# A change to a kernel

A Trainium2 kernel in raw Bass. Each change is traced through the code before it is run; then its result is given, and at the end why.

## The inputs

From the reference program:

~~~python
kernel_name = 'mk_decoder_preln_d1_seqx_r4_0e5453'
~~~

The reference program's inputs, by name, type and shape:

~~~text
x: float32 [8, 512, 256]
ctx_1024: float32 [8, 512, 256]
L0_attn_W_A: float32 [16, 256]
L0_attn_W_V: float32 [256, 256]
L0_attn_W_O: float32 [256, 256]
L0_attn_b_O: float32 [256]
L0_xattn_WK: float32 [256, 256]
L0_xattn_WV: float32 [256, 256]
L0_xattn_WQ: float32 [256, 256]
L0_ffn_router_w: float32 [256, 16]
L0_ffn_wg_r: float32 [16, 256, 64]
L0_ffn_wu_r: float32 [16, 256, 64]
L0_ffn_wd_r: float32 [16, 64, 256]
L0_ffn_wg_s: float32 [2, 256, 128]
L0_ffn_wu_s: float32 [2, 256, 128]
L0_ffn_wd_s: float32 [2, 128, 256]
~~~

## The kernel

This version passes the check below. Parts that the changes do not touch are left out, as marked.

~~~python
from contextlib import ExitStack
import concourse.bass as bass
from concourse import mybir
P = 128
ALU = mybir.AluOpType
ACT = mybir.ActivationFunctionType
AX = mybir.AxisListType
F32 = mybir.dt.float32
F16 = mybir.dt.float16
BF16 = mybir.dt.bfloat16
U32 = mybir.dt.uint32
I32 = mybir.dt.int32
B, S, E = 8, 512, 256
H, D = 16, 16
NE, MR = 16, 64
C = S // P
K2 = E // P
NSH = 2
PAIRS = NE * MR // P
MID = NSH + PAIRS
# ... lines 21 to 25 left out
WARM = 48
X_H = 256.0
X_W = 64.0
X_Z = 4096.0
X_V = 16.0
X_MIX = 64.0
# ... lines 32 to 38 left out
SCORE = ["z", "g0", "g1", "g2", "s0", "s1", "g3", "s2", "g4", "s3", "g5", "g6", "g7", "g8", "g9", "none"]
ROWS = ["empty", "v0", "v2", "u0", "o0", "o2", "u1", "u2", "u3", "u4", "u5", "u6", "u7", "u8", "u9", "none"]
AHEAD = 3
# ... lines 42 to 48 left out
    def __init__(self, sem, per_round, before=0):
        self.sem, self.per_round, self.before = sem, per_round, before
    def at(self, n, count):
        return n * self.per_round + (count + self.before)
class Banks:
# ... lines 54 to 69 left out
    def reach(self, eng, signal, it, use=None):
        key = (id(eng), signal is self.ready)
        at = self.reached.get(key, 0)
# ... lines 73 to 80 left out
    def take(self, dve, it, use):
        self.reach(dve, self.taken, it, use)
# ... lines 83 to 85 left out
def three_passes(pe, out, stationary, moving, start, stop, **kw):
    pe.matmul(out, stationary[0], moving[0], start=start, stop=False, **kw)
    pe.matmul(out, stationary[0], moving[1], start=False, stop=False, **kw)
    return pe.matmul(out, stationary[1], moving[0], start=False, stop=stop, **kw)
def decoder_layer(nc, x, xr, ctxT, wa, wv, wo, bo, wq, wk, wvx, rw, gu_s, wd_s, gu_r, wd_r, out):
    with ExitStack() as ctx:
# ... lines 92 to 97 left out
        def sig(name, per_batch, before=0):
            return Signal(sem(name), per_batch, before)
# ... lines 100 to 111 left out
        ident16 = sb("ident16", [P, P], BF16)
        future = sb("future", [P, P], BF16)
# ... lines 114 to 129 left out
        toep = sb("toep", [P, 2, H, S], F16)
        val = sb("val", [P, 2, C, E], F16)
        cT_in = sb("cT_in", [P, K2, S])
        cT = sb("cT", [P, 2, K2, S], F16)
        mix = sb("mix", [P, K2, 2, C, P], F16)
# ... lines 135 to 139 left out
        h2 = sb("h2", [P, C, E])
# ... lines 141 to 193 left out
        LATE_PIECES = 2
        pieces = [(n, slice(None), slice(None)) for n in range(names.index("gu_r"))]
# ... lines 196 to 200 left out
        staged, at = {}, 0
# ... lines 202 to 224 left out
        score = Banks(SCORE, [bank(f"score{k}") for k in range(2)], sem("score_ready"), sem("score_taken"))
        rows = Banks(ROWS, [bank(f"rows{k}") for k in range(2)], sem("rows_ready"), sem("rows_taken"))
        wide = bank("wide", [P, 2, 512])
# ... lines 228 to 230 left out
        z_dram = nc.dram_tensor("z_scratch", [B, 2 * H, ZROW], F16, kind="Internal").ap()
# ... lines 232 to 273 left out
        h3T_hi = sig("h3T_hi", 2)
        z_maxed = sig("z_maxed", 2)
        z_exped = sig("z_exped", 1)
        z_summed = sig("z_summed", 1)
# ... lines 278 to 284 stand in the diff
        mix_split = sig("mix_split", 2)
        mixT_moved = [sig(f"mixT_moved{g}", 16) for g in range(K2)]
        row_max = sig("row_max", C)
        score_maxed = sig("score_maxed", C)
# ... lines 289 to 300 left out
        tanh_done = sig("tanh_done", MID)
        opened = sig("opened", PAIRS)
        gated_done = sig("gated_done", MID)
        mid_hi = sig("mid_hi", MID)
        mid_split = sig("mid_split", MID, MID)
        y_ready = sig("y_ready", 2)
        y_taken = sig("y_taken", 2, 4)
# ... lines 308 to 312 left out
        def parts(t, *index):
            return [t[(slice(None), a, *index)] for a in range(2)]
# ... lines 315 to 341 left out
        def _(sp):
            def load_x(b, turned_in=None):
# ... lines 344 to 351 left out
                some = slice(2, C) if first else slice(0, C)
                sp.dma_start(x_in[:, some], rows_of[:, some]).then_inc(x_loaded.sem, 16)
            def load_residual(b):
                if not isinstance(b, int) or b > 0:
                    sp.wait_ge(rows.taken.sem, rows.is_taken(b, "o2"))
                sp.dma_start(x_bo[:], x[b].rearrange("(c p) e -> p c e", p=P)).then_inc(xb_loaded.sem, 16)
            def move_mix(b):
                for g in range(K2):
                    hold(sp, mix_split, mix_split.at(b - 1, g + 1))
                    sp.dma_start(mixT_by_k[:, g].rearrange("p a (c s) -> p (a c) s", s=P),
                                 mix[:, g].rearrange("p a c e -> p (a c e)"), transpose=True).then_inc(mixT_moved[g].sem, 16)
            def move_h1(b):
                sp.wait_ge(rows.ready.sem, rows.is_ready(b - 1, "v2"))
# ... lines 365 to 392 left out
            def finish(it, b):
                spread_comb(it, b)
                for g in range(2):
                    sp.wait_ge(y_taken.sem, y_taken.at(b, g + 1))
# ... lines 397 to 419 left out
            def iteration(it, f, m, d, n, c=None):
# ... lines 421 to 438 left out
                    load_residual(it)
                if f:
                    sp.wait_ge(z_stored.sem, z_stored.at(it, 16))
# ... lines 442 to 448 stand in the diff
                            src = z_dram[it, a * H:(a + 1) * H, PAD - P + 1:ZROW][heads]
                            skewed = bass.AP(src.tensor, src.offset, [[1, P], [ZROW, heads.stop - heads.start], [1, S]])
                            sp.dma_start(toep[:, a, heads], skewed).then_inc(
# ... lines 452 to 467 left out
                if c is not None:
# ... lines 469 to 475 left out
                if d:
                    sp.wait_ge(y_taken.sem, y_taken.at(it - 2, 2))
# ... lines 478 to 480 left out
            sp.wait_ge(w_lo, len(pieces) - LATE_PIECES)
# ... lines 482 to 484 left out
        def _(pool):
            pool.memset(zeros16[:], 0.0).then_inc(const_made, 1)
            pool.memset(ident[:], 0.0).then_inc(const_made, 1)
            pool.memset(future[:], 0.0).then_inc(const_made, 1)
# ... lines 489 to 493 left out
            pool.affine_select(out=future[:], in_=future[:], compare_op=ALU.is_ge, fill=NEG, base=0,
# ... lines 495 to 497 left out
            pool.tensor_copy(ident16[:], ident[:]).then_inc(const_made, 1)
            pool.sem_inc(x_kept.sem, 1)
            pool.sem_inc(mid_split.sem, MID)
            def reciprocal_deviation(b, n, half=0):
                some = slice(2 * half, 2 * half + 2) if n == 2 else slice(0, C)
                hold(pool, aggr_done[n], aggr_done[n].at(b, half + 1))
                pool.tensor_scalar(var_eps[n][:, some], mean_var[n][:, some, 1], EPS, X_H ** -2, ALU.add,
                                   ALU.mult).then_inc(eps_added[n].sem, 1)
# ... lines 506 to 508 left out
            def make_shift(b):
                pool.tensor_scalar(minus_mean[:, 2:C], mean_var[1][:, 2:C, 0], -1.0, None,
                                   ALU.mult).then_inc(mean_turned.sem, 1)
                pool.wait_ge(mean_turned.sem, mean_turned.at(b, 1))
                pool.wait_ge(rstd_done[1].sem, rstd_done[1].at(b, 1))
                pool.tensor_tensor(shift[:, 2:C], minus_mean[:, 2:C], rstd[1][:, 2:C], ALU.mult).then_inc(shift_made.sem, 1)
            def make_x_shift(b):
                pool.tensor_scalar(x_minus_mean[:], mean_var[0][:, :, 0], -1.0, None,
                                   ALU.mult).then_inc(x_mean_turned.sem, 1)
                pool.wait_ge(x_mean_turned.sem, x_mean_turned.at(b, 1))
                pool.wait_ge(rstd_done[0].sem, rstd_done[0].at(b, 1))
                pool.tensor_tensor(x_shift[:], x_minus_mean[:], rstd[0][:], ALU.mult).then_inc(x_shift_made.sem, 1)
# ... lines 521 to 569 left out
            for half in range(2):
                some = slice(2 * half, 2 * half + 2)
# ... lines 572 to 574 left out
                pool.tensor_scalar(var_eps[0][:, some], mean_var[0][:, some, 1], EPS, X_H ** -2, ALU.add,
                                   ALU.mult).then_inc(eps, 1)
                pool.wait_ge(eps, 1)
                pool.tensor_tensor(rstd[0][:, some], var_eps[0][:, some], minus_half[:, some],
# ... lines 579 to 581 left out
        def _(act):
            act.sem_inc(y_stored.sem, 16)
            def part_weights(some):
                for i in some:
                    n, k, at = pieces[i]
                    name, _, dst, _, _ = loads[n]
                    act.wait_ge(gu_r_loaded if name == "gu_r" and k.start == 1 else w_loaded[n], 16)
                    act.activation(dst[:, 0, k, at], staged[name][:, k, at], ACT.Copy, scale=X_W).then_inc(w_hi, 1)
            def part_product():
                for k in range(K2):
                    act.wait_ge(qk_product, k + 1)
                    act.activation(w_qk[:, 0, k], wide[:, k, 0:E], ACT.Copy,
                                   scale=X_QK / (X_W * X_W * 16)).then_inc(qk_hi, 1)
            def part_turned(it, b, dst, hi, use):
                for k in range(K2):
                    act.wait_ge(turned.ready.sem, turned.is_ready(it, f"{use}.{k}"))
                    act.activation(dst[:, 0, k], turned.bank(f"{use}.{k}")[:], ACT.Copy).then_inc(hi.sem, 1)
# ... lines 599 to 604 left out
            def part_h1(b):
# ... lines 606 to 608 left out
                act.activation(h1p[:, 0].rearrange("p k c e -> p c k e"), x_in[:].rearrange("p c (k e) -> p c k e", k=K2),
                               ACT.Copy).then_inc(h1p_hi.sem, 1)
            def normalise_last(b, it):
                act.wait_ge(shift_made.sem, shift_made.at(b, 1))
                act.wait_ge(turned.ready.sem, turned.was_ready(it, "h2.1"))
                for c in (2, 3):
                    last = act.activation(h2[:, c], x_res[:, c], ACT.Identity, bias=shift[:, c:c + 1],
# ... lines 616 to 627 stand in the diff
                act.activation(val[:, 0, c:c + 2].rearrange("p c e -> p (c e)"), rows.bank(f"v{c}")[:], ACT.Copy,
                               scale=X_V / (X_H * X_W)).then_inc(val_hi.sem, 1)
            def part_context_columns(n):
                act.wait_ge(c_loaded[n], 16)
                if n >= 2:
                    act.wait_ge(ctx_ready.sem, ctx_ready.at(n - 2, UNITS))
                for k in range(K2):
                    act.activation(cTs[n % 2][:, 0, k], cT_ins[n][:, k], ACT.Copy).then_inc(c_hi.sem, 1)
            def part_context(n, units):
                if n in SAME_PAIR and 0 in units:
                    act.wait_ge(ctx_stored[SAME_PAIR[n]], 32)
                for u in units:
                    act.wait_ge(ctx_ready.sem, ctx_ready.at(n, u + 1))
                    dst, scale = context_unit(n, u, 0)
                    act.activation(dst, wide[:, u % 2], ACT.Copy, scale=scale).then_inc(ctx_hi.sem, 1)
            def exp_scores(it, b, c):
                act.wait_ge(score_maxed.sem, score_maxed.at(b, c + 1))
                n = P * (c + 1)
                act.activation(prob[:, c % 2, 0:n], score.bank(f"s{c}")[:, 0:n], ACT.Exp, bias=s_bias[:, c:c + 1],
                               scale=1 / (X_Q * X_H), accum_out=s_sum[:, c:c + 1]).then_inc(prob_ready.sem, 1)
            def part_prob(it, b, c):
                act.wait_ge(turned.ready.sem, turned.is_ready(it, f"pt{c}"))
                n = P * (c + 1)
                act.activation(probT[:, 0, c % 2, 0:n], turned.bank(f"pt{c}")[:, 0:n], ACT.Copy,
                               scale=X_P).then_inc(probT_hi.sem, 1)
            def tanh(it, b, j, late=False):
                if not late or j < NSH:
                    act.wait_ge(mid_split.sem, mid_split.at(b, j + 1 - SLOTS))
                act.wait_ge(score.ready.sem, score.is_ready(it, f"g{j}"))
                act.activation(gate_slot(j, late), score.bank(f"g{j}")[:], ACT.Tanh,
                               scale=0.5 / (X_H * X_W)).then_inc(tanh_done.sem, 1)
            def part_mid(b, j, late=False):
                act.wait_ge(gated_done.sem, gated_done.at(b, j + 1))
                act.activation(mid_slot(j, 0, late), gate_slot(j, late), ACT.Copy).then_inc(mid_hi.sem, 1)
            def powers(b):
                act.wait_ge(shifted.sem, shifted.at(b, 2))
                act.activation(e2[:], e2_in[:], ACT.Exp).then_inc(l_exped.sem, 1)
                act.activation(l_exp[:], l_shift[:], ACT.Exp).then_inc(l_exped.sem, 1)
# ... lines 666 to 678 stand in the diff
                if not isinstance(b, int) or b > 0:
                    act.wait_ge(z_stored.sem, z_stored.at(b, 0))
                act.wait_ge(score.taken.sem, score.is_taken(b, "z"))
                act.activation(z_parts[:, 0], z_exp[:], ACT.Copy, scale=z_rsum[:]).then_inc(z_hi.sem, 1)
            def keep_x(b):
                act.wait_ge(h_ready[2].sem, h_ready[2].at(b, 2))
                act.wait_ge(y_stored.sem, y_stored.at(b, 0))
                act.activation(x_out[:], x_res[:], ACT.Copy).then_inc(x_kept.sem, 1)
            def z_powers(b):
                act.wait_ge(z_maxed.sem, z_maxed.at(b, 2))
                act.activation(z_exp[:], backwards(score.bank("z")[0:H, :]), ACT.Exp, bias=z_bias[:],
                               scale=D ** -0.5 / (X_H * X_W), accum_out=z_sum[:]).then_inc(z_exped.sem, 1)
            def iteration(it, f, m, d, n, c=None):
                first = f and m and not d
                if first:
                    part_context(1, (0, 1))
                    part_weights(range(MIDDLE, len(pieces) - LATE_PIECES - 2))
# ... lines 696 to 702 left out
                for g in range(K2):
                    if first:
                        take_first_mix(g)
                    elif m:
                        take_mix(it - 1, g)
                if first:
                    part_weights(range(len(pieces) - LATE_PIECES - 2, len(pieces) - LATE_PIECES))
                if f:
                    part_values(it, it, 0)
                if first:
                    part_context(1, (2,))
                    part_turned(it, it - 1, mixT, mixT_hi, "mix")
                    part_context_columns(2)
                if f:
                    part_values(it, it, 2)
# ... lines 718 to 742 left out
                if first:
                    act.wait_ge(w_lo, len(pieces) - LATE_PIECES)
# ... lines 745 to 782 left out
                if d and m:
                    act.wait_ge(rows.ready.sem, rows.is_ready(it, f"u{MID - 1}"))
# ... lines 785 to 805 left out
        def _(dve):
            turned.begin(dve, turned.taken, "h1.0")
            for banks in (score, rows):
# ... lines 809 to 811 left out
            dve.sem_inc(y_taken.sem, 4)
            def part_weights(some):
                for i in some:
                    n, k, at = pieces[i]
                    name, _, dst, _, _ = loads[n]
                    dve.wait_ge(w_hi, i + 1)
                    dve.scalar_tensor_tensor(dst[:, 1, k, at], staged[name][:, k, at], X_W, dst[:, 0, k, at],
                                             ALU.mult, ALU.subtract).then_inc(w_lo, 1)
            def part_product():
                for k in range(K2):
                    dve.wait_ge(qk_hi, k + 1)
                    dve.scalar_tensor_tensor(w_qk[:, 1, k], wide[:, k, 0:E], X_QK / (X_W * X_W * 16), w_qk[:, 0, k],
                                             ALU.mult, ALU.subtract).then_inc(qk_lo, 1)
# ... lines 825 to 834 left out
            def normalise(b, it, n, src, dst, half=0):
# ... lines 836 to 838 left out
                for c in range(2 * half, 2 * half + 2) if n else range(C):
                    last = dve.tensor_scalar(dst[:, c], src[:, c], mean_var[n][:, c, 0:1], rstd[n][:, c:c + 1],
                                             ALU.subtract, ALU.mult)
                    if c % 2:
                        last.then_inc(h_ready[n].sem, 1)
            def part_turned(it, b, dst, hi, use):
                for k in range(K2):
                    turned.take(dve, it, f"{use}.{k}")
                    dve.wait_ge(hi.sem, hi.at(b, k + 1))
                    dve.tensor_tensor(dst[:, 1, k], turned.bank(f"{use}.{k}")[:], dst[:, 0, k],
                                      ALU.subtract).then_inc(turned.taken.sem, 1)
            def part_h1(b):
                dve.wait_ge(h1p_hi.sem, h1p_hi.at(b - 3, 1))
# ... lines 852 to 861 stand in the diff
                dve.wait_ge(score.ready.sem, score.is_ready(b, "z"))
                dve.reduce_max(z_nmax[:], score.bank("z")[0:H, :], AX.X, negate=True).then_inc(z_maxed.sem, 1)
                dve.wait_ge(z_maxed.sem, z_maxed.at(b, 1))
                dve.tensor_scalar(z_bias[:], z_nmax[:], D ** -0.5 / (X_H * X_W), None,
                                  ALU.mult).then_inc(z_maxed.sem, 1)
            def part_values(it, b, c):
                rows.take(dve, it, f"v{c}")
                dve.wait_ge(val_hi.sem, val_hi.at(b, c // 2 + 1))
                dve.scalar_tensor_tensor(val[:, 1, c:c + 2].rearrange("p c e -> p (c e)"), rows.bank(f"v{c}")[:],
                                         X_V / (X_H * X_W), val[:, 0, c:c + 2].rearrange("p c e -> p (c e)"),
                                         ALU.mult, ALU.subtract).then_inc(rows.taken.sem, 1)
            def part_context(n, units):
                for u in units:
                    dve.wait_ge(ctx_hi.sem, ctx_hi.at(n, u + 1))
                    hi, scale = context_unit(n, u, 0)
                    lo, _ = context_unit(n, u, 1)
                    dve.scalar_tensor_tensor(lo, wide[:, u % 2], scale, hi, ALU.mult,
                                             ALU.subtract).then_inc(ctx_taken.sem, 1)
            def score_max(it, b, c):
                score.take(dve, it, f"s{c}")
                dve.wait_ge(score.ready.sem, score.is_ready(it, f"s{c}"))
                dve.reduce_max(s_nmax[:, c:c + 1], score.bank(f"s{c}")[:, 0:P * (c + 1)], AX.X,
                               negate=True).then_inc(row_max.sem, 1)
                dve.wait_ge(row_max.sem, row_max.at(b, c + 1))
                dve.tensor_scalar(s_bias[:, c:c + 1], s_nmax[:, c:c + 1], 1 / (X_Q * X_H), None,
                                  ALU.mult).then_inc(score_maxed.sem, 1)
            def score_sum(it, b, c):
                dve.wait_ge(prob_ready.sem, prob_ready.at(b, c + 1))
                dve.tensor_scalar(s_scaled[:, c:c + 1], s_sum[:, c:c + 1], X_P * X_VX, None,
                                  ALU.mult).then_inc(prob_scaled.sem, 1)
                dve.wait_ge(prob_scaled.sem, prob_scaled.at(b, c + 1))
                dve.reciprocal(s_rsum[:, c:c + 1], s_scaled[:, c:c + 1]).then_inc(score.taken.sem, 1)
            def part_prob(it, b, c):
                turned.take(dve, it, f"pt{c}")
                dve.wait_ge(probT_hi.sem, probT_hi.at(b, c + 1))
                n = P * (c + 1)
                dve.scalar_tensor_tensor(probT[:, 1, c % 2, 0:n], turned.bank(f"pt{c}")[:, 0:n], X_P,
                                         probT[:, 0, c % 2, 0:n], ALU.mult, ALU.subtract).then_inc(turned.taken.sem, 1)
            def attended(it, c):
                turned.take(dve, it, f"p{c}")
                dve.wait_ge(score.taken.sem, score.is_taken(it, f"s{c}"))
                dve.wait_ge(turned.ready.sem, turned.is_ready(it, f"p{c}"))
                dve.scalar_tensor_tensor(x_res[:, c], turned.bank(f"p{c}")[:, 0:E], s_rsum[:, c:c + 1], x_res[:, c],
                                         ALU.mult, ALU.add).then_inc(turned.taken.sem, 1)
            def open_gate(it, b, j, late=False):
                to = gate_slot(j, late)
                score.take(dve, it, f"g{j}")
                rows.take(dve, it, f"u{j}")
                dve.wait_ge(tanh_done.sem, tanh_done.at(b, j + 1))
                dve.scalar_tensor_tensor(to, to, 1.0, score.bank(f"g{j}")[:], ALU.add,
                                         ALU.mult).then_inc(score.taken.sem, 1)
                dve.wait_ge(score.taken.sem, score.is_taken(it, f"g{j}"))
                if j >= NSH and not late:
                    loaded = comb_loaded[2 * (j - NSH) // PAIRS]
                    dve.wait_ge(loaded.sem, loaded.at(b, 32))
                    dve.tensor_tensor(to, to, comb_rows[:, j - NSH], ALU.mult).then_inc(opened.sem, 1)
            def pass_gate(it, b, j, late=False):
# ... lines 919 to 921 left out
                dve.wait_ge(rows.ready.sem, rows.is_ready(it, f"u{j}"))
                dve.scalar_tensor_tensor(to, to, X_MID / (2 * (X_H * X_W) ** 2), rows.bank(f"u{j}")[:], ALU.mult,
                                         ALU.mult).then_inc(rows.taken.sem, 1)
                if j >= NSH and late:
                    return
                dve.wait_ge(rows.taken.sem, rows.is_taken(it, f"u{j}"))
                dve.sem_inc(gated_done.sem, 1)
            def weigh_gate(it, b, j):
                loaded = comb_loaded[2 * (j - NSH) // PAIRS]
                dve.wait_ge(loaded.sem, loaded.at(b, 32))
                dve.wait_ge(rows.taken.sem, rows.is_taken(it, f"u{j}"))
                to = gate_slot(j, True)
                dve.tensor_tensor(to, to, comb_rows[:, j - NSH], ALU.mult).then_inc(gated_done.sem, 1)
            def gate(it, b, j, late=False):
                open_gate(it, b, j, late)
                pass_gate(it, b, j, late)
            def add_y(b):
                dve.wait_ge(x_kept.sem, x_kept.at(b, 1))
                for g in range(2):
                    dve.wait_ge(y_ready.sem, y_ready.at(b, g + 1))
                    dve.scalar_tensor_tensor(
                        x_out[:, 2 * g:2 * g + 2], wide[:, g].rearrange("p (c e) -> p c e", c=2),
                        1 / (X_MID * X_W), x_out[:, 2 * g:2 * g + 2], ALU.mult, ALU.add).then_inc(y_taken.sem, 1)
            def finish(it, b):
                route(it, b)
                add_y(b - 1)
                gate(it, b, 0, late=True)
                score.take(dve, it, "g1")
# ... lines 950 to 962 stand in the diff
                                  1 / (X_H * X_W), None, ALU.mult).then_inc(turned.taken.sem, 1)
                hold(dve, turned.taken, turned.is_taken(it - 1, "logit"))
                turned.reach(dve, turned.taken, it - 1)
                turned.take(dve, it, "combT")
                for c in range(C):
                    last = dve.max(top[:, c], logit[:, c])
                last.then_inc(topped.sem, 1)
                hold(dve, topped, topped.at(b, 1))
# ... lines 971 to 976 stand in the diff
                dve.wait_ge(top_found.sem, top_found.at(b, 1))
                dve.tensor_copy(top_f[:], top_i[:, :, 0:2]).then_inc(weighed.sem, 1)
            def z_invert(b):
                dve.wait_ge(z_exped.sem, z_exped.at(b, 1))
                dve.tensor_scalar(z_scaled[:], z_sum[:], 1 / X_Z, None, ALU.mult).then_inc(z_summed.sem, 1)
                dve.wait_ge(z_summed.sem, z_summed.at(b, 1))
                dve.reciprocal(z_rsum[:], z_scaled[:]).then_inc(score.taken.sem, 1)
            def part_z(b):
                dve.wait_ge(z_hi.sem, z_hi.at(b, 1))
                dve.scalar_tensor_tensor(z_parts[:, 1], z_exp[:], z_rsum[:], z_parts[:, 0], ALU.mult,
                                         ALU.subtract).then_inc(z_split.sem, 1)
            def weigh(b):
                dve.wait_ge(l_exped.sem, l_exped.at(b, 2))
                dve.reduce_sum(l_sum[:], l_exp[:], AX.X).then_inc(weighed.sem, 1)
                dve.tensor_scalar(w_one[:], e2[:], 1.0, None, ALU.add).then_inc(weighed.sem, 1)
                dve.wait_ge(weighed.sem, weighed.at(b, 3))
                dve.scalar_tensor_tensor(w_den[:], l_sum[:], 1e-9, w_one[:], ALU.mult, ALU.add).then_inc(weighed.sem, 1)
# ... lines 994 to 996 left out
                dve.tensor_tensor(w_2[:], w_1[:], e2[:], ALU.mult).then_inc(weighed.sem, 1)
            def combine(b):
                dve.wait_ge(weighed.sem, weighed.at(b, 6))
                for c in range(C):
                    dve.tensor_scalar(comb1[:, c], expert_no[:], top_f[:, c, 0:1], w_1[:, c:c + 1],
                                      ALU.is_equal, ALU.mult)
                    last = dve.tensor_scalar(comb2[:, c], expert_no[:], top_f[:, c, 1:2], w_2[:, c:c + 1],
                                             ALU.is_equal, ALU.mult)
                last.then_inc(weighed.sem, 1)
                dve.wait_ge(weighed.sem, weighed.at(b, 7))
                dve.tensor_tensor(comb[:], comb1[:], comb2[:], ALU.add).then_inc(weighed.sem, 1)
            def take_comb(it):
                turned.take(dve, it, "combT")
                dve.wait_ge(turned.ready.sem, turned.is_ready(it, "combT"))
                dve.tensor_copy(combT[:], turned.bank("combT")[0:NE, :]).then_inc(turned.taken.sem, 1)
# ... lines 1012 to 1017 left out
            def iteration(it, f, m, d, n, c=None):
                first = f and m and not d
                if first:
                    part_context(1, (0, 1))
                    rows.take(dve, it, "v0")
                    part_weights(range(MIDDLE, len(pieces) - LATE_PIECES - 2))
                if f and d and c != 6:
                    z_invert(it)
# ... lines 1026 to 1049 stand in the diff
                if f:
                    part_values(it, it, 2)
                if first:
                    part_context(1, (3,))
                    rows.take(dve, it, "o0")
                    turned.take(dve, it, "h2.0")
                    z_max(it)
                if f and not m:
                    x_statistics(1)
                    part_context(0, (0, 1))
                    normalise(1, 0, 0, x_in, x_in)
# ... lines 1061 to 1069 stand in the diff
                    dve.wait_ge(x_biased.sem, x_biased.at(it - 1, 1))
                    dve.wait_ge(x_kept.sem, x_kept.at(it - 2, 1))
                    for k in range(0, C, 2):
                        rows.take(dve, it, f"o{k}")
                        dve.wait_ge(rows.ready.sem, rows.is_ready(it, f"o{k}"))
                        dve.scalar_tensor_tensor(x_res[:, k:k + 2],
                                                 rows.bank(f"o{k}")[:].rearrange("p (c e) -> p c e", c=2),
                                                 1 / (X_MIX * X_W), x_bo[:, k:k + 2], ALU.mult,
                                                 ALU.add).then_inc(rows.taken.sem, 1)
                        hold(dve, rows.taken, rows.is_taken(it, f"o{k}"))
                        last = statistics(1, x_res, range(k, k + 2))
                        if c is not None:
                            part_context(c, (k // 2,))
                    aggregate(it - 1, 1, last)
                if c is not None:
                    part_context(c, range(2, UNITS))
                if d:
                    gate(it, it - 2, 1)
                if first:
                    part_context(2, (0, 1))
                if m:
                    normalise(it - 1, it, 1, x_res, h2)
# ... lines 1092 to 1098 left out
                if m:
                    part_turned(it, it - 1, h2T, h2T_hi, "h2")
# ... lines 1101 to 1110 left out
                for j in range(AHEAD, MID):
                    at = j - AHEAD
# ... lines 1113 to 1199 left out
        def _(pe):
# ... lines 1201 to 1226 left out
            def project(it, use, src, w):
                rows.fill(pe, it, use)
                for c in range(2):
                    at = P * (int(use[-1]) + c)
                    for k in range(K2):
                        last = three_passes(pe, rows.bank(use)[:, E * c:E * c + E], parts(src, k, slice(at, at + P)),
                                            parts(w, k, slice(None)), start=(k == 0), stop=(k == K2 - 1))
                last.then_inc(rows.ready.sem, 1)
            def project_mix(it, first):
                for use in ("o0", "o2"):
                    rows.fill(pe, it, use)
                    for k in range(K2):
                        if use == "o0" and first:
                            pe.wait_ge(turned.taken.sem, turned.is_taken(it, f"mix.{k}"))
                        elif use == "o0":
                            pe.wait_ge(mixT_moved[k].sem, mixT_moved[k].at(it - 2, 16))
                        for c in range(2):
                            at = P * (int(use[-1]) + c)
                            last = three_passes(pe, rows.bank(use)[:, E * c:E * c + E], parts(mixT, k, slice(at, at + P)),
                                                parts(w_o, k, slice(None)), start=(k == 0 and c == 0), stop=(k == K2 - 1),
                                                skip_group_check=True)
                    last.then_inc(rows.ready.sem, 1)
            def context(n, units):
                if 0 in units:
                    pe.wait_ge(c_split.sem, c_split.at(n, K2))
                for u in units:
                    if ctx_taken.at(n, u - 1) > 0:
                        pe.wait_ge(ctx_taken.sem, ctx_taken.at(n, u - 1))
                    for c in range(2):
                        for k in range(K2):
                            if u < K2:
                                if c:
                                    continue
                                last = three_passes(pe, wide[:, u], parts(w_qk, k, slice(P * u, P * u + P)),
                                                    parts(cTs[n % 2], k, slice(None)), start=(k == 0),
                                                    stop=(k == K2 - 1))
                            else:
                                at = P * (2 * (u - K2) + c)
                                last = three_passes(pe, wide[:, u % 2, E * c:E * c + E],
                                                    parts(cTs[n % 2], k, slice(at, at + P)),
                                                    parts(w_vx, k, slice(None)), start=(k == 0), stop=(k == K2 - 1))
                    last.then_inc(ctx_ready.sem, 1)
            def logits(it):
                turned.fill(pe, it, "logit")
                pe.wait_ge(turned.taken.sem, turned.is_taken(it, "h3.1"))
                for q in range(C):
                    for k in range(K2):
                        last = three_passes(pe, turned.bank("logit")[:, NE * q:NE * q + NE],
                                            parts(h3T, k, slice(P * q, P * q + P)), parts(w_r, k, slice(None)),
                                            start=(k == 0), stop=(k == K2 - 1))
                last.then_inc(turned.ready.sem, 1)
                turned.reach(pe, turned.ready, it)
            def z_product(b):
                score.fill(pe, b, "z")
                for k in range(K2):
# ... lines 1282 to 1303 stand in the diff
                to = score.bank(f"s{c}")
                score.fill(pe, it, f"s{c}")
                for k in range(K2):
                    three_passes(pe, to[:, 0:n], parts(qT, k, slice(P * c, P * c + P)), parts(h2T, k, slice(0, n)),
                                 start=(k == 0), stop=False, skip_group_check=True)
                pe.matmul(to[:, n - P:n], ident16[:], future[:], start=False, stop=True,
                          skip_group_check=True).then_inc(score.ready.sem, 1)
# ... lines 1311 to 1317 left out
            def attend(it, c):
                turned.fill(pe, it, f"p{c}")
                pe.wait_ge(turned.taken.sem, turned.is_taken(it, f"pt{c}"))
                for t in range(c + 1):
                    last = three_passes(pe, turned.bank(f"p{c}")[:, 0:E], parts(probT, c % 2, slice(P * t, P * t + P)),
                                        parts(vx, t, slice(None)), start=(t == 0), stop=(t == c))
                last.then_inc(turned.ready.sem, 1)
            def gate_up(it, j, late=False, some=slice(None)):
                halves = ((0, score, f"g{j}"), (P, rows, f"u{j}"))
                for at, banks, use in halves[::-1] if j == AHEAD and not late else halves[some]:
                    banks.fill(pe, it, use)
                    for k in range(K2):
                        last = three_passes(pe, banks.bank(use)[:],
                                            parts(w_gu, k, slice(2 * P * j + at, 2 * P * j + at + P)),
                                            parts(h3T, k, slice(None)), start=(k == 0), stop=(k == K2 - 1))
                    last.then_inc(banks.ready.sem, 1)
# ... lines 1334 to 1339 left out
            def down(b, j, late=False):
                pe.wait_ge(mid_split.sem, mid_split.at(b, j + 1))
                halves = [mid_slot(j, a, late) for a in range(2)]
                for c in range(C):
                    last = three_passes(pe, wide[:, c // 2, E * (c % 2):E * (c % 2) + E],
                                        [half[:, P * c:P * c + P] for half in halves], parts(w_d, j, slice(None)),
                                        start=(j == 0 and c % 2 == 0), stop=(j == MID - 1), skip_group_check=True)
                    if j == MID - 1 and c % 2:
                        last.then_inc(y_ready.sem, 1)
            def finish(it, b):
                gate_up(it, 0, late=True)
                gate_up(it, 1, late=True)
                gate_up(it, 2, late=True)
                turn_comb(it)
                pe.wait_ge(y_taken.sem, y_taken.at(b, 0))
                down(b, 0, late=True)
                gate_up(it, 3, late=True)
                gate_up(it, 4, late=True)
# ... lines 1358 to 1370 stand in the diff
                if c == 6:
                    logits(it - 1)
                if f and m and (not d or c == 6):
                    pe.wait_ge(turned.taken.sem, turned.is_taken(it - 1, "h1.1"))
                    z_product(it)
                if c == 6:
                    project(it, "v0", h1T, w_v)
                if m:
                    if first:
# ... lines 1380 to 1391 stand in the diff
                if f and not d:
                    project(it, "v2", h1T, w_v)
                if first:
                    context(1, (3,))
                if f and not m:
# ... lines 1397 to 1412 stand in the diff
                    down(it - 2, 0)
                if d:
                    gate_up(it, 2, some=slice(0, 1))
                if first:
                    context(2, range(UNITS))
                    context(3, (0,))
                if m:
                    turn_halves(it, "h2", h2, h_ready[1], it - 1, h2_normed)
                if d:
                    gate_up(it, 2, some=slice(1, 2))
                if first:
                    context(3, (1,))
                if d and m:
                    down(it - 2, 1)
                if m:
# ... lines 1428 to 1430 left out
                    pe.wait_ge(turned.taken.sem, turned.is_taken(it, "h2.1"))
                    scores(it, 0)
                    scores(it, 1)
                if c == 6:
                    pe.wait_ge(w_lo, len(pieces))
                for j in range(AHEAD, MID):
                    if d and m and j == MID - 1:
                        gate_up(it, j, some=slice(0, 1))
                        turn_halves(it, "h3", h3, h_ready[2], it - 1)
                        gate_up(it, j, some=slice(1, 2))
                    elif d:
                        gate_up(it, j)
                    if m:
                        at = j - AHEAD
# ... lines 1445 to 1456 left out
                    if d and m and j <= C:
                        down(it - 2, j - 1)
                    if d and (C + 1 if m else AHEAD) < j < MID - 1:
                        down(it - 2, j - 2)
# ... lines 1461 to 1464 left out
                if d and m:
                    down(it - 2, MID - 3)
                if n and d:
                    score.reach(pe, score.ready, it)
                    pe.wait_ge(h1T_moved.sem, h1T_moved.at(it - 2, 16))
                    z_product(it + 1)
                elif n:
                    pe.wait_ge(h_ready[0].sem, h_ready[0].at(it + 1, 2))
                    turn(it, "h1", x_in)
                if d:
                    down(it - 2, MID - 2)
                if d:
                    rows.reach(pe, rows.ready, it)
# ... lines 1478 to 1481 left out
                if d:
                    down(it - 2, MID - 1)
# ... lines 1484 to 1487 left out
                if not d:
                    for banks in (rows, score) if m else (turned, rows, score):
                        banks.reach(pe, banks.ready, it)
                elif not n:
                    score.reach(pe, score.ready, it)
            pe.wait_ge(const_made, 9)
            for n in range(WARM):
# ... lines 1495 to 1500 stand in the diff
            pe.wait_ge(w_lo, EARLY)
            for n in range(K2):
                for k in range(K2):
                    last = three_passes(pe, wide[:, n, 0:E], parts(w_q, k, slice(P * n, P * n + P)),
                                        parts(w_k, k, slice(None)), start=(k == 0), stop=(k == K2 - 1))
# ... lines 1506 to 1508 left out
            pe.wait_ge(w_lo, len(pieces) - LATE_PIECES)
# ... lines 1510 to 1550 left out
~~~

## The check

Each version is built for the chip and then run in the instruction-level simulator with its race detector on. The run must end, and the outputs must be finite and agree with the reference within bounds. A version can fail by a data race, a semaphore race, a deadlock, NaN or inf, wrong values, a read of memory that it has not written, or a refusal by the build. The simulator fills memory that was never written with NaN and refuses most reads of bytes that still belong to an earlier tile. The race detector takes semaphore waits and drains, with what follows from them, as order. Queue order serves between TensorE's matmuls and transposes, except in the row-tile case below; on another engine it does not order a compute instruction's write after an earlier compute instruction's read, whatever the distance. It also counts as data races, when nothing orders them, two engines on one PSUM bank and 32-partition quadrant, reads included; two matmuls from different row tiles of one tiling mode into one bank and quadrant; and two Pool instructions in which different Q7 cores both read or both write the same 16 partitions, the cores being counted from each operand's start partition. A wait on an engine's compute instruction covers its earlier compute instructions. Most reads of SBUF or PSUM bytes last written under another tensor's name are refused, padding included.

## Change 1, to the kernel above

~~~diff
--- before.py
+++ after.py
@@ -278,7 +278,8 @@
         z_hi = sig("z_hi", 1)
         z_split = sig("z_split", 1)
         val_hi = sig("val_hi", C // 2)
-        mix_ready = sig("mix_ready", 2)
+        mix_ready = sig("mix_ready", 2 * K2)
+        mix_summed = sig("mix_summed", 2 * K2)
         mix_taken = sem("mix_taken")
         mixT_hi = sig("mixT_hi", 2)
         mix_hi = sig("mix_hi", 2)
@@ -442,7 +443,7 @@
                     if not m:
                         sp.wait_ge(pads_stored, 16)
                     if m:
-                        sp.wait_ge(mix_ready.sem, mix_ready.at(it - 1, 2))
+                        sp.wait_ge(mix_ready.sem, mix_ready.at(it - 1, 2 * K2))
                     for g in range(1 if m else 2):
                         heads = slice(0, H) if m else slice(H // 2 * g, H // 2 * g + H // 2)
                         for a in range(2):
@@ -616,12 +617,12 @@
                                           scale=rstd[1][:, c:c + 1])
                 last.then_inc(h2_normed.sem, 1)
             def take_first_mix(g):
-                act.wait_ge(mix_ready.sem, mix_ready.at(0, g + 1))
-                act.activation(h2[:, :, P * g:P * g + P], wide[:, g].rearrange("p (c e) -> p c e", c=C), ACT.Copy,
+                act.wait_ge(mix_summed.sem, mix_summed.at(0, 2 * g + 2))
+                act.activation(h2[:, :, P * g:P * g + P], h2[:, :, P * g:P * g + P], ACT.Copy,
                                scale=X_MIX / (X_Z * X_V)).then_inc(mix_taken, 1)
             def take_mix(b, g):
-                act.wait_ge(mix_ready.sem, mix_ready.at(b, g + 1))
-                act.activation(mix[:, g, 0].rearrange("p c e -> p (c e)"), wide[:, g], ACT.Copy,
+                act.wait_ge(mix_summed.sem, mix_summed.at(b, 2 * g + 2))
+                act.activation(mix[:, g, 0], h2[:, :, P * g:P * g + P], ACT.Copy,
                                scale=X_MIX / (X_Z * X_V)).then_inc(mix_hi.sem, 1)
             def part_values(it, b, c):
                 act.wait_ge(rows.ready.sem, rows.is_ready(it, f"v{c}"))
@@ -666,13 +667,14 @@
             def finish(it, b):
                 powers(b)
                 tanh(it, b, 0, late=True)
-                keep_x(b)
                 tanh(it, b, 1, late=True)
                 part_mid(b, 0, late=True)
                 tanh(it, b, 2, late=True)
                 part_mid(b, 1, late=True)
                 for j in range(AHEAD, MID):
                     tanh(it, b, j, late=True)
+                    if j == AHEAD:
+                        keep_x(b)
                     for i in LATE_AFTER.get(j, ()):
                         part_mid(b, i, late=True)
             def part_z(b):
@@ -852,10 +854,15 @@
                 hi, lo = (h1p[:, a].rearrange("p k c e -> p c k e") for a in range(2))
                 dve.tensor_tensor(lo, x_in[:].rearrange("p c (k e) -> p c k e", k=K2), hi,
                                   ALU.subtract).then_inc(h1p_split.sem, 1)
+            def sum_mix(b, t):
+                dve.wait_ge(mix_ready.sem, mix_ready.at(b, t + 1))
+                dve.reduce_sum(h2[:, :, P // 2 * t:P // 2 * t + P // 2],
+                               wide[:, t % 2].rearrange("p (a c e) -> p c e a", a=2, c=C),
+                               AX.X).then_inc(mix_summed.sem, 1)
             def part_mix(b, g):
                 dve.wait_ge(mix_hi.sem, mix_hi.at(b - 1, g + 1))
-                hi, lo = (mix[:, g, a].rearrange("p c e -> p (c e)") for a in range(2))
-                dve.scalar_tensor_tensor(lo, wide[:, g], X_MIX / (X_Z * X_V), hi, ALU.mult,
+                hi, lo = (mix[:, g, a] for a in range(2))
+                dve.scalar_tensor_tensor(lo, h2[:, :, P * g:P * g + P], X_MIX / (X_Z * X_V), hi, ALU.mult,
                                          ALU.subtract).then_inc(mix_split.sem, 1)
             def z_max(b):
                 score.take(dve, b, "z")
@@ -950,13 +957,14 @@
                 rows.take(dve, it, "u1")
                 weigh(b)
                 combine(b)
-                take_comb(it)
                 for j in range(1, MID):
                     gate(it, b, j, late=True)
+                    if j == 1:
+                        take_comb(it)
                     for i in LATE_AFTER.get(j, ()):
                         weigh_gate(it, b, i)
                 add_y(b)
-            def route(it, b):
+            def route(it, b, mixed=None):
                 turned.take(dve, it - 1, "logit")
                 dve.wait_ge(turned.ready.sem, turned.is_ready(it - 1, "logit"))
                 dve.tensor_scalar(logit[:], turned.bank("logit")[:, 0:C * NE].rearrange("p (c e) -> p c e", c=C),
@@ -971,6 +979,8 @@
                 for c in range(C):
                     last = dve.max_index(top_i[:, c], top[:, c], logit[:, c])
                 last.then_inc(top_found.sem, 1)
+                if mixed is not None:
+                    sum_mix(mixed, 0)
                 dve.tensor_tensor(e2_in[:], top[:, :, 1], top[:, :, 0], ALU.subtract).then_inc(shifted.sem, 1)
                 dve.tensor_tensor(l_shift[:], logit[:], top[:, :, 0:1].to_broadcast([P, C, NE]),
                                   ALU.subtract).then_inc(shifted.sem, 1)
@@ -1026,24 +1036,35 @@
                 if d:
                     if f:
                         rows.take(dve, it, "v0")
-                    route(it, it - 2)
+                    route(it, it - 2, it - 1 if m else None)
+                    if m:
+                        sum_mix(it - 1, 1)
+                    if not f:
+                        score.take(dve, it, "g0")
+                        rows.take(dve, it, "u0")
                 if c == 6:
                     z_max(it)
                     z_invert(it)
                 if f and d:
                     part_z(it)
+                if d and m:
+                    sum_mix(it - 1, 2)
+                    sum_mix(it - 1, 3)
                 if d:
                     weigh(it - 2)
+                if first:
+                    sum_mix(it - 1, 0)
+                    sum_mix(it - 1, 1)
+                    part_weights(range(len(pieces) - LATE_PIECES - 2, len(pieces) - LATE_PIECES))
+                    sum_mix(it - 1, 2)
+                    sum_mix(it - 1, 3)
+                if f:
+                    part_values(it, it, 0)
                 if d and m:
                     part_mix(it - 1, 0)
+                    part_mix(it - 1, 1)
                 if d:
                     combine(it - 2)
-                if d and m:
-                    part_mix(it - 1, 1)
-                if first:
-                    part_weights(range(len(pieces) - LATE_PIECES - 2, len(pieces) - LATE_PIECES))
-                if f:
-                    part_values(it, it, 0)
                 if first:
                     part_context(1, (2,))
                     part_turned(it, it - 1, mixT, mixT_hi, "mix")
@@ -1061,9 +1082,8 @@
                     turned.take(dve, it, "h1.0")
                     part_context(0, (2, 3))
                 if d:
+                    gate(it, it - 2, 0)
                     take_comb(it)
-                if d and m:
-                    gate(it, it - 2, 0)
                 if c == 6:
                     part_weights(range(len(pieces) - LATE_PIECES, len(pieces)))
                 if m:
@@ -1282,22 +1302,27 @@
                     last = three_passes(pe, score.bank("z")[0:H, :], parts(w_a, k, slice(None)),
                                         parts(h1T, k, slice(None)), start=(k == 0), stop=(k == K2 - 1))
                 last.then_inc(score.ready.sem, 1)
-            def toeplitz(it, b, g):
+            def toeplitz(it, b, t):
                 first = isinstance(b, int) and b == 0
-                if first and g == 0:
+                if first and t == 0:
                     pe.wait_ge(first_toep_loaded, 32)
-                elif first or g == 0:
+                elif t == (2 if first else 0):
                     pe.wait_ge(toep_loaded.sem, toep_loaded.at(b, 32))
-                if g == 0:
+                if t == 0:
                     pe.wait_ge(rows.taken.sem, rows.is_taken(it - 1, "v2"))
-                pe.wait_ge(y_taken.sem, y_taken.at(b, g - 3))
-                for n in range(H // 2):
-                    head = H // 2 * g + n
-                    acc = wide[:, g].rearrange("p (c h d) -> p c h d", c=C, d=D)[:, :, n]
+                if t < 2:
+                    pe.wait_ge(y_taken.sem, y_taken.at(b, t - 3))
+                else:
+                    pe.wait_ge(mix_summed.sem, mix_summed.at(b, t - 1))
+                for n in range(H // 4):
+                    head = H // 4 * t + n
+                    acc = wide[:, t % 2].rearrange("p (a c h d) -> p a c h d", a=2, c=C, d=D)[:, :, :, n]
                     for delta in range(C):
-                        last = three_passes(pe, acc[:, delta:C, :], parts(toep, head, slice(P * delta, P * delta + P)),
-                                            parts(val, slice(0, C - delta), slice(D * head, D * head + D)),
-                                            start=(delta == 0), stop=(delta == C - 1), skip_group_check=True)
+                        skew, at = slice(P * delta, P * delta + P), slice(D * head, D * head + D)
+                        pe.matmul(acc[:, :, delta:C], toep[:, 0, head, skew], val[:, :, 0:C - delta, at],
+                                  start=(delta == 0), stop=False, skip_group_check=True)
+                        last = pe.matmul(acc[:, 0, delta:C], toep[:, 1, head, skew], val[:, 0, 0:C - delta, at],
+                                         start=False, stop=(delta == C - 1), skip_group_check=True)
                 last.then_inc(mix_ready.sem, 1)
             def scores(it, c):
                 n = P * (c + 1)
@@ -1358,13 +1383,12 @@
                 down(b, 1, late=True)
                 gate_up(it, 5, late=True)
                 gate_up(it, 6, late=True)
+                gate_up(it, 7, late=True)
                 down(b, 2, late=True)
-                gate_up(it, 7, late=True)
+                gate_up(it, 8, late=True)
                 down(b, 3, late=True)
-                gate_up(it, 8, late=True)
-                down(b, 4, late=True)
                 gate_up(it, 9, late=True)
-                for j in range(5, MID):
+                for j in range(4, MID):
                     down(b, j, late=True)
             def iteration(it, f, m, d, n, c=None):
                 first = f and m and not d
@@ -1380,12 +1404,12 @@
                         pe.wait_ge(ctx_taken.sem, ctx_taken.at(1, 2))
                     else:
                         pe.wait_ge(ctx_taken.sem, ctx_taken.at(5 if c == 6 else 6 if c == 7 else B - 1, UNITS))
-                    toeplitz(it, it - 1, 0)
-                    toeplitz(it, it - 1, 1)
+                    for t in range(2 * K2):
+                        toeplitz(it, it - 1, t)
                 if f:
                     project(it, "v2" if d else "v0", h1T, w_v)
                 if first:
-                    pe.wait_ge(mix_taken, 1)
+                    pe.wait_ge(mix_summed.sem, mix_summed.at(0, 3))
                     context(1, (2,))
                     pe.wait_ge(mix_taken, K2)
                     turn(it, "mix", h2)
@@ -1397,16 +1421,16 @@
                     pe.wait_ge(w_lo, MIDDLE)
                     pe.wait_ge(qk_lo, 2)
                     context(0, range(UNITS))
-                if d and m:
+                if d:
+                    gate_up(it, 0)
+                    gate_up(it, 1, some=slice(0, 1))
                     turn_comb(it)
-                if d:
-                    gate_up(it, 0)
                 if m:
                     project_mix(it, first)
                 if c is not None:
                     context(c, range(UNITS))
                 if d:
-                    gate_up(it, 1)
+                    gate_up(it, 1, some=slice(1, 2))
                 if d and m:
                     if c is not None:
                         pe.wait_ge(ctx_taken.sem, ctx_taken.at(c, UNITS))
@@ -1495,6 +1519,8 @@
                 pe.matmul(wide[:, 0, 0:P], ident16[:], future[:], start=True, stop=True, skip_group_check=True)
             turn_halves(-1, "h1", x_in, h_ready[0], 0)
             turned.reach(pe, turned.ready, -1)
+            for n in range(WARM // 3):
+                pe.matmul(wide[:, 0, 0:P], ident16[:], future[:], start=True, stop=True, skip_group_check=True)
             pe.wait_ge(w_lo, 1)
             pe.wait_ge(turned.taken.sem, turned.is_taken(-1, "h1.1"))
             z_product(0)
~~~

### Trace

**Step 1. Hunks in order.**
- 278: `mix_ready` per round 2 → 2*K2 = 4; new semaphore `mix_summed`, 4 per round.
- 442: SP's reload of `toep` waits for `mix_ready` count 4.
- 616: `take_first_mix` and `take_mix` on ACT read `h2`, not `wide`, and wait on `mix_summed` count 2g+2.
- 666: in `finish` on ACT, `keep_x` moves to after `tanh` 3.
- 852: new `sum_mix` on DVE, from `wide[:, t % 2]` to `h2`; `part_mix` reads `h2`.
- 950, 971: `take_comb` moves; `route` gets an optional `sum_mix(mixed, 0)`.
- 1026: the DVE iteration is reordered, with `sum_mix` 0..3 added in the `d and m` and `first` cases.
- 1061: gate 0 goes before `take_comb`.
- 1282: `toeplitz` runs in four quarters, two matmuls per delta.
- 1358, 1380, 1397, 1495: PE reorderings, a new wait before `context(1, (2,))`, and extra warm matmuls.

**Step 2. Are the matmuls of `toeplitz` right in arithmetic and bits?** The bank is cut as "p (a c h d)" = 2·4·4·16 = 512 fp32, one bank. For t=0, n=0, delta=0, the first matmul writes a=0,1, c=0..3, d=0..15 with start; the second adds toep-lo × val-hi into a=0. For delta=3 only c=3 is written, from val chunk 0. The sum over a is hi·hi + lo·hi + hi·lo, the same three products as before. The start of head n=1 clears the bits of the whole bank, as the Trainium skill's PSUM page says, but not the data. Head 0 is already complete, so nothing more is accumulated there. For t=3, n=3, head = 15 and the columns are 240..255. The shapes [P,2,C-delta,16] agree on both sides.

**Step 3. Is `sum_mix` legal, and does it cover `h2`?** The input "p c e a" is [P,4,64,2], reduced over a to [P,4,64]. Output columns are 64t..64t+63, so t=0..3 covers all 256. It has one PSUM input and an fp32 SBUF output. ACT's g=0 reads columns 0..127 after count 2, and g=1 reads 128..255 after count 4. Every byte is written before it is read.

**Step 4. Can PE overwrite a quarter that has not been summed?** For t=2, `mix_summed.at(b, t - 1)` is 4b+1, so sum 0 of bank 0 is done. For t=3 it is 4b+2, so sum 1 of bank 1 is done. In the first round, `context(1, (2,))` uses bank 0 and waits for count 3, which is sum 2. Unit 3 uses bank 1 and comes after `pe.wait_ge(mix_taken, K2)`, which needs ACT's g=1 and therefore count 4. In later rounds, `project_mix` waits for `mixT_moved`, behind `mix_split` and so behind all four sums, before `down` reuses `wide`. The banks are protected.

**Step 5. `val` and `h2` reuse in later rounds.** ACT's `part_values` comes after both `take_mix` calls, whose count 4 covers the last matmul that reads `val`. DVE's write of `normalise` into `h2` follows the wait for `rows.ready` "o0". That follows `mixT_moved` and `mix_split`, so DVE's own earlier read in `part_mix` is ordered by a semaphore chain. ACT's read is covered by `mix_hi`.

**Step 6. Does the first round progress? ACT's queue.** `first` is `f and m and not d`. ACT's iteration is not changed by the diff. It runs `part_weights(range(MIDDLE, len(pieces) - LATE_PIECES - 2))`, then the loop over g in 0,1 with `take_first_mix(g)`, and only then `part_weights(range(len(pieces) - LATE_PIECES - 2, len(pieces) - LATE_PIECES))`. Let L = len(pieces). LATE_PIECES is 2, so the second range is L-4, L-3. Each piece does `.then_inc(w_hi, 1)`. When ACT reaches the mix loop, the printed pieces up to L-5 give `w_hi` = L-4. Lines 696 to 702, between the two, are left out; the printed ranges already cover each piece once, with no gap for another increment there.

`take_first_mix(0)` waits for `mix_summed.at(0, 2)` = 2. `take_first_mix(1)` waits for `mix_summed.at(0, 4)` = 4.

**Step 7. DVE's queue in the same round.** The new order is `sum_mix(it - 1, 0)`, `sum_mix(it - 1, 1)`, `part_weights(range(L-4, L-2))`, `sum_mix(it - 1, 2)`, `sum_mix(it - 1, 3)`. The blocks under `d` are skipped. After the first two sums `mix_summed` = 2. `part_weights` on DVE then begins with i = L-4 and does `dve.wait_ge(w_hi, i + 1)`, that is `w_hi` ≥ L-3.

Who raises `w_hi` to L-3? ACT's second `part_weights`, which stands behind `take_first_mix(1)`. Who raises `mix_summed` to 4? Only sums 2 and 3, which stand behind DVE's `part_weights`. ACT and DVE are strict FIFO queues, as the Trainium skill's page on TensorE states, so neither can pass the blocked instruction.

**Step 8. Could another engine break the circle?** PE gets through t=2 and t=3 (`mix_summed` 1 and 2), raising `mix_ready` to 4, then stops at count 3 before `context(1, (2,))`. PE increments neither `w_hi` nor `mix_summed`. In the printed code `w_hi` rises only in ACT's `part_weights`, and `mix_summed` only in `sum_mix`. In the old code `take_first_mix` waited on `mix_ready`, from PE alone, so DVE's place in its queue did not matter there. The new dependence on DVE is what closes the cycle: DVE waits for w_hi = L-3, ACT for mix_summed = 4.

**Step 9. Remaining places.** `keep_x` after tanh 3 in `finish`: `add_y(b)` is DVE's last step there, so the wait on `x_kept` comes late on DVE too. Gate 0 before `take_comb` matches PE's `gate_up(it, 0)` before `turn_comb`; PE adds only the score half of g1, which needs a bank two places back. The extra warm matmuls write `wide[:, 0, 0:P]` on PE, from constants already waited for by `const_made`. Whether `h2` overlays a weight staging area is in lines left out.

**Step 10. Weighing.** The circular wait of steps 6 to 8 holds on every schedule, in the first round that has `first` true, before any mixed output is finished. No race appears in the printed lines ahead of it. The forecast is that the run stops with ACT held at `mix_summed` ≥ 4 and DVE held at `w_hi` ≥ L-3.

Verdict before the run: it deadlocks (chance of passing: 4 in 100).

### Result

The version deadlocked.

~~~text
DeadlockException: Deadlock detected!
simulate(): machine quiescent with 26 timeline(s) still parked — deadlock:
  core 0 I-1772: parked on SemWait { wait: SyncWait { sync_type: semaphore, id: 118, ant_name: Some("w_hi"), wait_mode: sem_ge_imm, wait_value: Some(12), wait_reg: None }, receive_overhead_ns: 7 }
  core 0 I-405: parked on SemWait { wait: SyncWait { sync_type: semaphore, id: 178, ant_name: Some("c_hi"), wait_mode: sem_ge_imm, wait_value: Some(5), wait_reg: None }, receive_overhead_ns: 35 }
  core 0 I-4115: parked on SemWait { wait: SyncWait { sync_type: semaphore, id: 196, ant_name: Some("mix_summed"), wait_mode: sem_ge_imm, wait_value: Some(3), wait_reg: None }, receive_overhead_ns: 12 }
[cut]
~~~

## Trying a fix

Steps 6 to 8 found it: DVE's `w_hi` ≥ 12 fits their L-3, so L is likely 15, and `mix_summed` ≥ 3 is PE's wait. Sums 2 and 3 must precede DVE's `part_weights`, restoring the order in which ACT serves mix and weights.

~~~diff
--- before.py
+++ after.py
@@ -1056,7 +1056,7 @@
                     sum_mix(it - 1, 0)
                     sum_mix(it - 1, 1)
-                    part_weights(range(len(pieces) - LATE_PIECES - 2, len(pieces) - LATE_PIECES))
                     sum_mix(it - 1, 2)
                     sum_mix(it - 1, 3)
+                    part_weights(range(len(pieces) - LATE_PIECES - 2, len(pieces) - LATE_PIECES))
                 if f:
                     part_values(it, it, 0)
~~~

Sums 2 and 3 need only PE's third and fourth quarters, which wait for sums 0 and 1. They raise `mix_summed` to 4, so ACT passes `take_first_mix(1)` and raises `w_hi` for DVE's two pieces; PE passes count 3 and later `mix_taken`. The move adds no semaphore or memory. The remaining risk is a fault hidden behind the deadlock, in the steady rounds, in `finish`, or where left-out lines overlay `h2`. That risk is moderate, so a pass is likelier than not. Chance of passing: 77 in 100.

The patched version passed the check.

The pass confirms that the start-up round, the steady rounds and `finish` end without a fault in this check; it was not run on a chip. The patch cures the circular wait and keeps every other part of the change. It gives up only the place of two weight pieces between sums 1 and 2, where DVE could not have split them: ACT writes their high parts after `take_first_mix(1)`, which needs sums 2 and 3. The change's other hunks passed only together, so none is proven alone.

## Why change 1 failed

The deciding rule is that ScalarE and VectorE queues are strict FIFO, as the Trainium skill's page on TensorE states; the cycle itself comes from the code. Before the change, `take_first_mix` waited on `mix_ready`, which PE alone raises, so a DVE held in `part_weights` did not block ACT. A chip with the same waits would hang too (not run).

The trace in hindsight. Steps 6 to 8 decided it and hold, but for one clause. The printed messages show the `w_hi` wait of DVE and the `mix_summed` wait of PE; ACT's wait for `mix_summed` ≥ 4 is not among the printed lines and follows from the code. Step 6's clause that the printed ranges cover each piece once is too wide: ACT's printed ranges run from `MIDDLE` to L-3, and those for its other pieces are in lines left out; the circle does not need them. Step 6 also leaned on left-out lines for ACT's code between its `part_weights` and the mix loop; the parked `w_hi` wait shows that nothing there supplied the missing increment. Step 9's doubt whether `h2` overlays a staging area rested on left-out lines; the patched version's pass shows no failure from it in this check.

To carry over. When a consumer's wait is moved from one engine's semaphore to a new one raised by another in-order engine, list what stands ahead of each new increment on that engine's queue, and check in every kind of round, the start-up round included, that none of it waits for work behind the consumer.
